# A change to a kernel

A Trainium2 kernel in raw Bass. Each change is traced through the code before it is run; then its result is given, and at the end why.

## The inputs

The reference program's inputs, by name, type and shape:

~~~text
x: float32 [8, 2048, 128]
adj: int32 [8, 2048, 2048]
L0_gnn_W1: float32 [8, 128, 32]
L0_gnn_a1: float32 [8, 64]
L0_gnn_W2: float32 [256, 128]
L0_gnn_a2: float32 [256]
L1_gnn_W_self: float32 [128, 128]
L1_gnn_b_self: float32 [128]
L1_gnn_W_neigh: float32 [128, 128]
L1_gnn_b_neigh: float32 [128]
L1_gnn_gamma: float32 [128]
L1_gnn_beta: float32 [128]
L2_gnn_W: float32 [128, 128]
L2_gnn_a: float32 [64, 1]
L3_gnn_W: float32 [128, 128]
L3_gnn_B: float32 [128, 128]
~~~

## The kernel

This version passes the check below. Parts that the changes do not touch are left out, as marked.

~~~python
from contextlib import ExitStack
import concourse.bass as bass
from concourse import mybir
ALU = mybir.AluOpType
ACT = mybir.ActivationFunctionType
AX = mybir.AxisListType.X
F8 = mybir.dt.float8e4
F32, BF16, F16 = mybir.dt.float32, mybir.dt.bfloat16, mybir.dt.float16
U8, I8, U32, I32 = mybir.dt.uint8, mybir.dt.int8, mybir.dt.uint32, mybir.dt.int32
P = 128
EPS = 1e-5
SLOPE = 0.2
# ... lines 13 to 15 left out
ONE8 = 56
# ... lines 17 to 27 left out
def build(nc, x, adj, W1, a1, W2, a2, Wself, bself, Wneigh, bneigh, gamma, beta, WC, aC, W3, B3, out):
    B, N, F = x.shape
    T = N // P
    LA = Layer("gat_heads", W1.shape[0], W1.shape[2], 1)
# ... lines 32 to 34 left out
    KW = N + KEYS
    SP3 = 3 * F + 2
    ROUNDS = B * T * N // KEYS
    SHARE = 2 * T // LA.H
# ... lines 39 to 45 left out
    with ExitStack() as ctx:
        def sb(name, shape, dt=F32):
            return ctx.enter_context(nc.sbuf_tensor(name, shape, dt))
        def sem(name):
            return ctx.enter_context(nc.semaphore(name))
        A = sb("A", [P, T, N], U8)
        AT = sb("AT", [P, T, N], U8)
# ... lines 53 to 64 left out
        Pbuf = sb("Pbuf", [P, 2, N])
        Rb = sb("Rb", [P, 2, N])
        hT = sb("hT", [P, 2, 2, P])
        iota = sb("iota", [P, N], F16)
# ... lines 69 to 72 left out
        before = sb("before", [T, T + 1])
        selfidx = sb("selfidx", [P, T])
        tmpi = sb("tmpi", [P, T], I32)
# ... lines 76 to 80 left out
        for L in (LA, LB, LC):
            Wf[L] = dict(cat=sb(L.name + "_cat", [P, L.KB, L.H * L.D + 2 * L.H]),
                         f1=sb(L.name + "_f1", [P, L.KB, L.H]), f2=sb(L.name + "_f2", [P, L.KB, L.H]))
        Wsn = sb("Wsn", [P, 2, F])
        W3s = sb("W3s", [P, 2, F])
        rowsb = sb("rowsb", [P, 4, F])
        deg = sb("deg", [P, T])
        lone = sb("lone", [P, T])
        lone_before = sb("lone_before", [P, T])
        selfkey = sb("selfkey", [P, T])
        aii = sb("aii", [P, T])
        small = sb("small", [P, 5, T])
        pooled = sb("pooled", [P, 2, F])
        count = sb("count", [P, 2, 1])
        stats = sb("stats", [P, T, 6])
        f2c = sb("f2c", [P, T, 16])
        Rc = sb("Rc", [P, T, 8])
        q = sb("q", [P, T, 8])
        d = sb("d", [P, T, 8])
        hsum = sb("hsum", [P, LA.H * LA.C])
        hpart = sb("hpart", [P, LA.H * LA.C])
        cmax = sb("cmax", [8, 1])
        cdiag = sb("cdiag", [8, 8])
        rden = sb("rden", [P, T])
        mdeg = sb("mdeg", [T, 2])
        mdegi = sb("mdegi", [T, 2], I32)
        cumf = sb("cumf", [1, T + 1])
        cum = sb("cum", [1, B * (T + 1)], I32)
# ... lines 109 to 115 stand in the diff
        stage_bf = Pbuf[:, 0, :].bitcast(BF16).rearrange("p (u n) -> p u n", u=2)
        PS3 = WHbuf[:, 0:T * SP3 // 2].bitcast(BF16).rearrange("p (t c) -> p t c", t=T)
        A8 = AT[:, :, :].bitcast(F8)
        Y = xcbuf[:, 0:T * F].rearrange("p (t f) -> p t f", t=T)
        Pflat = Pbuf[:, :, :].rearrange("p u n -> p (u n)")
        rest = Pbuf[:, 0, :].rearrange("p (t f) -> p t f", t=T)
        tiles_P = [Pbuf[:, 0, :], Pbuf[:, 1, :]]
        free_P = {LA: 2 * T, LB: 2, LC: 2 * T}
        marks = [half[:, k * (N // 4):(k + 1) * (N // 4)].bitcast(I32)
                 for half in (Hn2[:, :, :].rearrange("p t f -> p (t f)"), Pbuf[:, 0, :]) for k in range(4)]
        V = {L: [buffer[:, :, :].rearrange("p t f -> p (t f)").bitcast(BF16)[:, 0:T * 2 * L.G].rearrange("p (t x) -> p t x", t=T)
                 for buffer in pair] for L, pair in ((LA, (X2, Hn)), (LC, (X, Hn)))}
        def WH(L):
            at = T * LB.C if L is LC else 0
            return WHbuf[:, at:at + T * L.H * L.C].rearrange("p (t h c) -> p t h c", t=T, h=L.H)
        ps = ctx.enter_context(nc.psum_tensor("ps", [P, 8, 512], F32))
        psb = ps[:, :, :].rearrange("p b c -> p (b c)").bitcast(BF16).rearrange("p (b c) -> p b c", b=4)
# ... lines 133 to 139 stand in the diff
        rrows = nc.dram_tensor("rrows", [3, 8, N], F32, kind="Internal").ap()
        w_in = sem("w_in")
        w_fold = sem("w_fold")
        cchain = sem("cchain")
        consts = sem("consts")
        ready = sem("ready")
        settled = sem("settled")
        zero_in = sem("zero_in")
        x_in = sem("x_in")
        x1_out = sem("x1_out")
        bytes_out = sem("bytes_out")
        x1_in = sem("x1_in")
        A_in = sem("A_in")
        h0_out = sem("h0_out")
# ... lines 154 to 160 stand in the diff
        dg_done = sem("dg_done")
        deg_ps = sem("deg_ps")
        cum_ps = sem("cum_ps")
        lv = sem("lv")
        ln = [dict(root=sem(f"ln{k}_root"), st=sem(f"ln{k}_stats"), v=sem(f"ln{k}_chain"), h=sem(f"ln{k}_done")) for k in range(5)]
        S = {L: {k: sem(f"{L.name}_{k}") for k in (
            "T",
            "hT",
            "W",
            "ev",
            "row",
            "v",
            "hs",
            "hsc",
            "cb",
            "exp",
            "rst",
            "rin0", "rin1",
            "p",
            "pe",
            "sg",
            "sv",
            "sa",
            "e",
            "pv",
        )} for L in (LA, LB, LC)}
        tab_in = sem("tab_in")
        keyed = sem("keyed")
# ... lines 189 to 197 left out
        M = {m: {k: sem(f"{m}_{k}") for k in ("T", "hT", "W", "ev", "y")} for m in ("sage", "pool")}
# ... lines 199 to 211 left out
        def plain(eng):
            eng.wait_ge(ready, 1)
        def settle(eng):
            eng.sem_inc(settled, 1)
# ... lines 216 to 225 left out
        def pipeline(eng, load, heads_of, beside, middle, last_layer):
# ... lines 227 to 229 left out
            if B > 1:
                load(1, False)
                heads_of(1, False)
            if B > 2:
                with eng.Fori(0, B - 2) as b:
# ... lines 235 to 238 left out
            if B > 1:
                beside(B - 1, B - 2)
                middle(B - 2, False)
                last_layer(B - 2, None, False)
            beside(None, B - 1)
            middle(B - 1, True)
            last_layer(B - 1, None, True)
        block = ctx.enter_context(nc.Block())
        @block.sync
        def _(sp):
# ... lines 249 to 260 left out
            for dst, src in loads:
                sp.dma_start(dst, src).then_inc(w_in, 16)
# ... lines 263 to 265 left out
            def of(array, n):
                return array[bass.ds(n, 1)].rearrange("o p c -> (o p) c")
            def tile_of(buffer, t):
                return buffer[:, bass.ds(t, 1), :].rearrange("p o c -> p (o c)")
            def flat(buffer):
                return buffer[:, :, :].rearrange("p t f -> p (t f)")
            def exponentials(L, li, b):
                s = S[L]
                plain(sp)
                sp.wait_ge(s["exp"], b * EXPS[L] + 1)
                sp.dma_start(rrows[li, 0:L.H, :], f1row[0:L.H, :]).then_inc(s["rst"], 16)
                plain(sp)
                sp.wait_ge(s["rst"], b * 16 + 16)
                settle(sp)
            def head_rows(L, li, b, h, u):
                s = S[L]
                plain(sp)
                sp.wait_ge(s["sg"], (b * L.H + h) * T + T)
                settle(sp)
                src = rrows[li, bass.ds(h, 1), :].rearrange("o n -> (o n)")
                sp.dma_start(Rb[:, u, :], src.partition_broadcast(P)).then_inc(s[f"rin{u}"], 16)
            def store_lists(b, t):
                lo = sp.value_load(cum[0:1, bass.ds(b * (T + 1) + t, 1)], min_val=0, max_val=ROUNDS)
                hi = sp.value_load(cum[0:1, bass.ds(b * (T + 1) + t + 1, 1)], min_val=0, max_val=ROUNDS)
                with sp.Fori(lo, hi) as r:
                    plain(sp)
                    sp.wait_ge(idx_ready, r + 1)
                    sp.dma_start(lists[bass.ds(r, 1)].rearrange("o p k -> (o p) k"), found_idx[:, :]).then_inc(list_in, 16)
            def head_lists(lists_of, pair, u):
                graph, start, count = lists_of
                for k in range(count // 2) if u == 0 else range(count // 2, count):
                    store_lists(graph, pair * count + (start + k))
            def load(b, alone):
                with sp.Fori(0, T // 2) as tt:
# ... lines 300 to 316 stand in the diff
                    head_rows(LA, 0, b, u, u)
                plain(sp)
                sp.wait_ge(lv, b * LV_CHAIN + LV_CHAIN)
# ... lines 320 to 326 stand in the diff
                    for u in range(2):
                        head_lists(lists_of, hh, u)
                        head_rows(LA, 0, b, hh * 2 + (u + 2), u)
                    spill(hh)
                for u in range(2):
                    head_lists(lists_of, LA.H // 2 - 1, u)
                spill(LA.H // 2 - 1)
                plain(sp)
                sp.wait_ge(S[LA]["pe"], b * (LA.H * T) + LA.H * T + free_P[LA])
                sp.wait_ge(h0_out, b * 16 + 16)
                settle(sp)
                sp.dma_start(flat(Hn), h0).then_inc(h0_in, 16)
                if not alone:
                    restore(b, b)
            def beside(b, other):
                if b is None:
                    restore(other + 1, other)
                    return
                exponentials(LB, 1, b)
                sp.dma_start(Rb[:, 0, :], rrows[1, 0, :].partition_broadcast(P)).then_inc(S[LB]["rin0"], 16)
                if other is not None:
                    store_lists(b, LIST_LB)
                plain(sp)
                sp.wait_ge(ln[1]["h"], b * T + T)
                sp.dma_start(of(h1, b), flat(Hn)).then_inc(x1_out, 16)
                sp.dma_start(of(x1, b), flat(X)).then_inc(x1_out, 16)
                if other is not None:
                    plain(sp)
                    sp.wait_ge(maxima, b)
                    settle(sp)
                sp.dma_start(table[1:N + 1, :].rearrange("(t p) f -> p t f", p=P), Hn[:, :, :]).then_inc(tab_in, 16)
# ... lines 358 to 364 stand in the diff
                sp.wait_ge(out_done, after * 16)
                sp.wait_ge(S[LA]["pe"], latest * (LA.H * T) + LA.H * T + free_P[LA])
                settle(sp)
                sp.dma_start(flat(Hn2), of(h1, after - 1)).then_inc(x1_in, 16)
                sp.dma_start(flat(X2), of(x1, after - 1)).then_inc(x1_in, 16)
            def middle(b, alone):
                with sp.Fori(0, T) as t:
                    sp.dma_start(tile_of(AT, t), of(bytes_AT, b * T + t)).then_inc(AT_in, 16)
                exponentials(LC, 2, b)
                for u in range(2):
                    head_rows(LC, 2, b, u, u)
                for pair in range(LC.H // 2):
                    for u in range(2):
                        if not alone:
                            head_lists((b + 1, *LIST_LC), pair, u)
                        if pair < LC.H // 2 - 1:
                            head_rows(LC, 2, b, pair * 2 + u + 2, u)
                plain(sp)
# ... lines 383 to 389 stand in the diff
                    sp.wait_ge(S[LC]["pe"], b * (LC.H * T) + LC.H * T + free_P[LC])
                    settle(sp)
                    load(following, False)
                plain(sp)
                sp.wait_ge(x_done, b + 1)
                sp.dma_start(out[bass.ds(b, 1)].rearrange("o (t p) f -> p (o t) f", p=P), X2[:, :, :]).then_inc(out_done, 16)
            sp.sem_inc(out_done, 16)
            pipeline(sp, load, heads_of, beside, middle, last_layer)
            sp.wait_ge(out_done, B * 16 + 16)
        @block.gpsimd
        def _(pool):
            built = [0]
            def c(ins):
                built[0] += 1
                ins.then_inc(cchain, 1)
                pool.wait_ge(cchain, built[0])
            c(pool.memset(ones[:, :], 1.0))
            c(pool.memset(shiftq[:, :], GQ))
            c(pool.memset(shiftd[:, :], GD))
            c(pool.memset(eps[:, :], EPS))
            c(pool.memset(zero_row[:, :], 0.0))
            c(pool.memset(base[:, :], 0.0))
            c(pool.affine_select(out=ident[:, :], in_=ones[:, :], compare_op=ALU.is_equal, fill=0.0, base=0,
                                 pattern=[[-1, P]], channel_multiplier=1))
            c(pool.affine_select(out=before[:, :], in_=ones[0:T, 0:T + 1], compare_op=ALU.is_gt, fill=0.0, base=0,
                                 pattern=[[1, T + 1]], channel_multiplier=-1))
            c(pool.tensor_copy(identb[:, :], ident[:, :]))
            c(pool.affine_select(out=offdiag[:, :], in_=ones[:, :], compare_op=ALU.not_equal, fill=0.0, base=0,
                                 pattern=[[-1, P]], channel_multiplier=1))
            numbers = Rb[:, 0, :].bitcast(I32)
            c(pool.iota(numbers, [[1, N]], base=1, channel_multiplier=0))
# ... lines 421 to 423 left out
            def greater(v, a, b):
                v(pool.tensor_tensor(b, b, a, ALU.subtract))
                settle(pool)
                v(pool.tensor_scalar(b, b, 3.0e38, 0.0, ALU.min, ALU.max))
                v(pool.tensor_tensor(a, a, b, ALU.add))
            def fetch(r, slot):
                plain(pool)
                pool.wait_ge(list_in, r * 16 + 32)
                pool.dma_start(idx[:, slot, :], lists[bass.ds(r, 1)].rearrange("o p k -> (o p) k")).then_inc(idx_in[slot], 16)
            def rows_of(fetched, slot, dst):
                plain(pool)
                pool.wait_ge(idx_in[slot], fetched * 16)
                settle(pool)
# ... lines 437 to 440 left out
            def number(b, t):
                return pool.value_load(cum[0:1, bass.ds(b * (T + 1) + t, 1)], min_val=0, max_val=ROUNDS)
            def tile(b, t, last):
# ... lines 444 to 447 left out
                    plain(pool)
                    pool.wait_ge(idx_in[1], lo * 16 + 16)
                pool.sem_inc(merged, MERGE)
                with pool.Fori(lo + 1, hi) as r:
                    if last:
                        fetch(r, 1)
                    rows_of(r + 1 if last else r, 1, G)
                    v = Chain(pool, merged, r * MERGE, MERGE)
                    for half in range(2):
                        plain(pool)
                        for k in range(half * KEYS // 2, (half + 1) * KEYS // 2):
                            pool.wait_ge(got[k], r * 16 + 16)
                        if half == 1 and not last:
                            fetch(r + 1, 1)
                        part = slice(half * KEYS // 2, (half + 1) * KEYS // 2)
                        greater(v, best[:, part, :], G[:, part, :])
                    v.end()
                    settle(pool)
                if not last:
                    fetch(hi, 0)
                v = Chain(pool, tree, (b * T + t) * TREE, TREE)
                for width in (4, 2, 1):
                    greater(v, best[:, 0:width, :], best[:, width:2 * width, :])
                settle(pool)
                v(pool.tensor_copy(Agg[:, bass.ds(t, 1), :].rearrange("p o f -> p (o f)"), best[:, 0, :]))
                v.end()
                if not last:
# ... lines 475 to 495 stand in the diff
                plain(act)
                act.wait_ge(ln[k]["v"], b * LN_CHAIN + 5)
                act.activation(small[:, 4, :], small[:, 4, :], ACT.Sqrt, bias=eps[:, 0:1], scale=1.0 / F).then_inc(ln[k]["root"], 1)
                plain(act)
                act.wait_ge(ln[k]["v"], (b + 1) * LN_CHAIN)
                with act.Fori(0, T) as t:
                    act.activation(dst[:, bass.ds(t, 1), :], src[:, bass.ds(t, 1), :], func,
                                   bias=small[:, 1, bass.ds(t, 1)], scale=small[:, 0, bass.ds(t, 1)]).then_inc(ln[k]["h"], 1)
            def prepare(L, b):
                s = S[L]
                with act.Fori(0, T // 2) as tt:
                    for u in range(2):
                        n = b * T + tt * 2 + u
                        plain(act)
                        act.wait_ge(s["T"], n + 1)
                        act.wait_ge(s["W"], n + 1)
                        act.activation(hT[:, u, 0:L.KB, :], ps[:, u, 0:L.KB * P].rearrange("p (k c) -> p k c", k=L.KB),
                                       ACT.Copy).then_inc(s["hT"], 1)
                    for u in range(2):
                        n = b * T + tt * 2 + u
                        plain(act)
                        act.wait_ge(s["W"], n + 3)
                        for k, row in enumerate((f1row, f2row)):
                            act.activation(row[0:L.H, bass.ds(tt * (2 * P) + u * P, P)],
                                           ps[0:L.H, 4 + u, k * P:(k + 1) * P], ACT.Copy).then_inc(s["row"], 1)
                plain(act)
                act.wait_ge(s["v"], b * PREP_CHAIN[L] + 4)
                act.activation(f1row[0:L.H, :], f2row[0:L.H, :], ACT.Exp, bias=shiftq[0:L.H, 0:1], scale=1.0).then_inc(s["exp"], 1)
                plain(act)
                act.wait_ge(s["v"], b * PREP_CHAIN[L] + 7)
                act.activation(q[:, :, 0:L.H], f2c[:, :, 0:L.H], ACT.Exp, bias=shiftq[:, 0:1], scale=1 - SLOPE).then_inc(s["exp"], 1)
                act.activation(d[:, :, 0:L.H], f2c[:, :, 0:L.H], ACT.Exp, bias=shiftd[:, 0:1], scale=SLOPE).then_inc(s["exp"], 1)
                if L is not LB:
                    plain(act)
                    act.wait_ge(s["v"], b * PREP_CHAIN[L] + 9)
                    act.activation(Rc[:, :, 0:L.H], f2c[:, :, L.H:2 * L.H], ACT.Exp, bias=shiftq[:, 0:1], scale=1.0).then_inc(s["exp"], 1)
                plain(act)
                act.wait_ge(s["hs"], b + 1)
                act.activation(hsum[:, 0:L.H * L.C], ps[:, 6, 0:L.H * L.C], ACT.Copy).then_inc(s["hsc"], 1)
            def elu_exp(L, n, h):
                plain(act)
                act.wait_ge(S[L]["pv"], n * POST[L] + MINNED[L] + 2 * POST[L])
                E = xc[:, :, h * L.D:(h + 1) * L.D] if L is LA and isinstance(h, int) else \
                    xc[:, :, bass.ds(h * L.D, L.D)] if L is LA else xcbuf[:, T * F:2 * T * F]
                act.activation(E, E, ACT.Exp).then_inc(S[L]["e"], 1)
            def rounded(L, m, u, k):
# ... lines 542 to 547 left out
                act.activation(v, Zs.rearrange("p (t g c) -> p t g c", t=T, g=2), ACT.Copy).then_inc(s["sa"], 1)
            def signs(L, b, h, u, following, ended):
                s, n = S[L], b * L.H + h
                hs = slice(h, h + 1) if isinstance(h, int) else bass.ds(h, 1)
                plain(act)
                act.wait_ge(s[f"rin{u}"], b * (L.H // 2 * 16) + (h - u) * 8 + 16)
                for jb in range(T):
                    plain(act)
                    act.wait_ge(s["pe"], n * T + (jb + 1 + 2 * T - RING))
                    act.activation(marks[(u * T + jb) % RING].bitcast(I8), Rb[:, u, :], ACT.Sign,
                                   bias=q[:, jb, hs], scale=-1.0).then_inc(s["sg"], 1)
# ... lines 559 to 564 left out
            def heads(L, b):
# ... lines 566 to 568 left out
                settle(act)
                with act.Fori(0, L.H // 2 - 1) as hh:
                    signs(L, b, hh * 2 + 1, 1, True, True)
                    signs(L, b, hh * 2 + 2, 0, True, True)
# ... lines 573 to 575 left out
            def sage_operands(b):
                s = M["sage"]
                with act.Fori(0, T // 2) as tt:
# ... lines 579 to 581 left out
                    act.activation(hT[:, :, :, :], ps[:, 6, :].rearrange("p (u k c) -> p u k c", u=2, k=2),
                                   ACT.Copy).then_inc(s["hT"], 2)
            def operands(m, b, results, following=None):
                with act.Fori(0, T // 2) as tt:
                    if following is not None:
                        cast(following, tt)
                    for u in range(2):
                        n = b * T + tt * 2 + u
                        plain(act)
                        act.wait_ge(M[m]["T"], n + 1)
                        act.wait_ge(M[m]["W"], n + 1)
                        act.activation(hT[:, u, :, :], ps[:, u, 0:2 * P].rearrange("p (k c) -> p k c", k=2),
                                       ACT.Copy).then_inc(M[m]["hT"], 1)
                    if results:
                        for u in range(2):
                            plain(act)
                            act.wait_ge(M[m]["W"], b * T + tt * 2 + (u + 3))
                            act.activation(Y[:, bass.ds(tt * 2 + u, 1), :],
                                           ps[:, 2 + u, 0:F].rearrange("p (o f) -> p o f", o=1), ACT.Copy).then_inc(M[m]["ev"], 1)
            def store_lists(b, t):
                lo = act.value_load(cum[0:1, bass.ds(b * (T + 1) + t, 1)], min_val=0, max_val=ROUNDS)
                hi = act.value_load(cum[0:1, bass.ds(b * (T + 1) + t + 1, 1)], min_val=0, max_val=ROUNDS)
                with act.Fori(lo, hi) as r:
                    plain(act)
                    act.wait_ge(idx_ready, r + 1)
                    act.dma_start(lists[bass.ds(r, 1)].rearrange("o p k -> (o p) k"), found_idx[:, :]).then_inc(list_in, 16)
            def cast(b, tt):
                for u in range(2):
                    n = b * T + tt * 2 + u
# ... lines 611 to 620 stand in the diff
            def heads_of(b, alone):
                norm(0, b, X, Hn, ACT.Relu)
                prepare(LA, b)
                plain(act)
                act.wait_ge(lv, b * LV_CHAIN + LV_CHAIN)
                settle(act)
                plain(act)
                act.wait_ge(h0_out, b * 16 + 16)
                if not (alone or (isinstance(b, int) and b == 1)):
                    act.wait_ge(out_done, b * 16)
                settle(act)
                heads(LA, b)
            def beside(b, other):
                if b is not None:
                    prepare(LB, b)
                if other is not None:
                    sage_operands(other)
                    norm(4, other, Y, Y, ACT.Identity)
                    norm(2, other, X2, Hn2, ACT.Relu)
                if b is not None:
                    elu_exp(LB, b, 0)
                    norm(1, b, X, Hn, ACT.Relu)
            def middle(b, alone):
                prepare(LC, b)
                plain(act)
                act.wait_ge(tab_in, (b + (1 if alone else 2)) * 16)
                act.wait_ge(x1_out, (b + (1 if alone else 2)) * 32)
                settle(act)
                heads(LC, b)
            def last_layer(b, following, alone):
                norm(3, b, X2, Hn2, ACT.Relu)
                plain(act)
                act.wait_ge(ln[3]["h"], b * T + T)
                act.activation(PS3[:, :, 0:F], Hn2[:, :, :], ACT.Copy).then_inc(part, 1)
                for k in (1, 2):
                    plain(act)
                    act.wait_ge(rest_done, b * 2 + k)
                    act.activation(PS3[:, :, k * F:(k + 1) * F], rest, ACT.Copy).then_inc(part, 1)
                if not alone:
                    store_lists(b + 1, LIST_L3)
# ... lines 661 to 667 stand in the diff
                act.sem_inc(S[L]["sg"], 2 * T)
            for m in ("sage", "pool"):
                act.sem_inc(M[m]["hT"], 2)
            act.sem_inc(M["pool"]["ev"], 2)
            act.sem_inc(list_in, 16)
            act.wait_ge(ready, 1)
            pipeline(act, load, heads_of, beside, middle, last_layer)
        @block.vector
        def _(dve):
            def statistics(k, b, src):
                settle(dve)
                with dve.Fori(0, T) as t:
                    dve.bn_stats(stats[:, bass.ds(t, 1), :].rearrange("p o c -> p (o c)"),
                                 src[:, bass.ds(t, 1), :].rearrange("p o c -> p (o c)")).then_inc(ln[k]["st"], 1)
                moments(k, b)
            def moments(k, b):
                deviations(k, b)()
            def deviations(k, b):
                plain(dve)
                dve.wait_ge(ln[k]["st"], (b + 1) * T)
                v = Chain(dve, ln[k]["v"], b * LN_CHAIN, LN_CHAIN)
                mean_e, m2_e, mean_o, m2_o = (stats[:, :, i] for i in (1, 2, 4, 5))
                v(dve.tensor_tensor(small[:, 2, :], mean_e, mean_o, ALU.add))
                v(dve.tensor_tensor(small[:, 3, :], mean_e, mean_o, ALU.subtract))
                v(dve.tensor_tensor(small[:, 4, :], m2_e, m2_o, ALU.add))
                v(dve.scalar_tensor_tensor(small[:, 3, :], small[:, 3, :], F / 4, small[:, 3, :], ALU.mult, ALU.mult))
                v(dve.tensor_tensor(small[:, 4, :], small[:, 4, :], small[:, 3, :], ALU.add))
                def inverse():
# ... lines 696 to 701 left out
            def prepare(L, b):
                s, wh = S[L], WH(L)
                settle(dve)
                with dve.Fori(0, T // 2) as tt:
                    for u in range(2):
# ... lines 707 to 709 left out
                        dve.tensor_copy(wh[:, bass.ds(tt * 2 + u, 1), :, 0:L.D].rearrange("p o h d -> p (o h) d"),
                                        ps[:, 2 + u, 0:L.H * L.D].rearrange("p (h d) -> p h d", h=L.H)).then_inc(s["ev"], 1)
                        dve.tensor_copy(f2c[:, bass.ds(tt * 2 + u, 1), 0:2 * L.H].rearrange("p o h -> p (o h)"),
# ... lines 713 to 739 left out
            def weigh(L, slot, loaded, h, hn, between=()):
# ... lines 741 to 743 left out
                for jb in range(T):
                    plain(dve)
                    dve.wait_ge(s["pe"], hn * T + (jb + 1))
                    dve.scalar_tensor_tensor(tiles_P[jb % 2], Rb[:, slot, :], q[:, jb, h], AT[:, jb, :],
# ... lines 748 to 751 left out
            def split(L, m, h, u, k):
# ... lines 753 to 756 left out
                if k == 0:
                    hs = slice(h, h + 1) if isinstance(h, int) else bass.ds(h, 1)
# ... lines 759 to 764 left out
            def mask(L, hn, u, between=()):
                s = S[L]
                for jb in range(T):
                    k = u * T + jb
                    A32 = AT[:, jb, :].bitcast(I32)
# ... lines 770 to 776 left out
            def finish_head(L, h, hn, lone):
# ... lines 778 to 783 left out
                hsl = slice(h, h + 1) if isinstance(h, int) else bass.ds(h, 1)
                hs = hsum[:, h * C:(h + 1) * C] if isinstance(h, int) else hsum[:, bass.ds(h * C, C)]
# ... lines 786 to 797 left out
                at = slice(h * D, (h + 1) * D) if isinstance(h, int) else bass.ds(h * D, D)
# ... lines 799 to 835 left out
            def heads(L, b, lone, lists=None):
                def head(h, pair, u, following, ended):
# ... lines 838 to 841 left out
                    if lists:
                        graph, start, count = lists
                        share = range(count // 2) if u == 0 else range(count // 2, count)
                        beside += list_tiles(graph, [pair * count + (start + k) for k in share], END_AT + 1)
# ... lines 846 to 851 left out
                settle(dve)
                with dve.Fori(0, L.H // 2 - 1) as hh:
                    head(hh * 2 + 1, hh, 1, True, True)
                    head(hh * 2 + 2, hh + 1, 0, True, True)
# ... lines 856 to 860 left out
            def list_tile(b, t):
                lo = []
                def number(t):
                    settle(dve)
                    return dve.value_load(cum[0:1, bass.ds(b * (T + 1) + t, 1)], min_val=0, max_val=ROUNDS)
                def keys():
                    v = Chain(dve, keyed, (b * T + t) * 3, 3)
                    v(dve.scalar_tensor_tensor(key[:, 0:N], A[:, bass.ds(t, 1), :].rearrange("p o n -> p (o n)"), 0.0, iota[:, :],
                                               ALU.is_gt, ALU.mult))
                    block_keys = key[:, bass.ds(t * P, P)]
                    v(dve.tensor_tensor(block_keys, block_keys, offdiag[:, :], ALU.mult))
                    v(dve.tensor_copy(key[:, N:N + 1], selfkey[:, bass.ds(t, 1)]))
                    v.end()
                    dve.sem_inc(removed, 1)
# ... lines 875 to 877 left out
                def other_rounds():
                    with dve.Fori(lo[0] + 1, number(t + 1)) as r:
# ... lines 880 to 884 left out
            def greatest(r):
                settle(dve)
# ... lines 887 to 893 left out
                settle(dve)
# ... lines 895 to 905 left out
                w = Wf[L]
                for k in range(L.KB):
                    for e, dst in ((0, w["f1"]), (1, w["f2"])):
                        wv = w["cat"][:, k, 0:L.H * L.D].rearrange("p (h d) -> p h d", h=L.H)
                        pv = prod[:, 0:L.H * L.D].rearrange("p (h d) -> p h d", h=L.H)
                        vec = av[:, :, e, :] if L is not LC else av[:, 0:1, e, :].broadcast_to([P, L.H, L.D])
                        f(dve.tensor_tensor(pv, wv, vec, ALU.mult))
                        f(dve.tensor_reduce(dst[:, k, :], pv, AX, ALU.add))
                    f(dve.tensor_copy(w["cat"][:, k, L.H * L.D:L.H * L.D + L.H], w["f2"][:, k, :]))
                    f(dve.tensor_copy(w["cat"][:, k, L.H * L.D + L.H:], w["f1"][:, k, :]))
            f(dve.tensor_tensor(rowsb[:, 0, :], rowsb[:, 0, :], rowsb[:, 1, :], ALU.add))
            for L in (LA, LB, LC):
                dve.sem_inc(S[L]["ev"], 4)
                dve.sem_inc(S[L]["pv"], 2 * POST[L])
            dve.sem_inc(at_done, 2)
            f(dve.memset(key[:, N:KW], 0.0))
            f(dve.memset(lone[:, :], 0.0))
            f(dve.memset(cumf[:, :], 0.0))
            dve.sem_inc(M["sage"]["ev"], 2)
            dve.sem_inc(pool_v, 2 * POOL_CHAIN)
            dve.memset(keys8[:, :], 0.0).then_inc(ready, 1)
            dve.wait_ge(ready, 1)
            def take(b, tt):
                for u in range(2):
                    n = b * T + tt * 2 + u
                    plain(dve)
                    dve.wait_ge(at_ps, n + 3)
# ... lines 933 to 940 stand in the diff
            def load(b, alone):
                with dve.Fori(0, T // 2) as tt:
                    take(b, tt)
            def heads_of(b, alone):
                plain(dve)
                dve.wait_ge(x_in, (b + 1) * T * 16)
                statistics(0, b, X)
                v = Chain(dve, lv, b * LV_CHAIN, LV_CHAIN)
                plain(dve)
                dve.wait_ge(dg_done, (b + 1) * T)
                v(dve.tensor_copy(lone_before[:, :], lone[:, :]))
                v(dve.tensor_reduce(aii[:, :], Dg, AX, ALU.add))
                v(dve.tensor_scalar(lone[:, :], deg[:, :], 0.0, None, ALU.is_equal))
                v(dve.tensor_tensor(aii[:, :], deg[:, :], aii[:, :], ALU.subtract))
                v(dve.scalar_tensor_tensor(selfkey[:, :], aii[:, :], 0.0, selfidx[:, :], ALU.is_equal, ALU.mult))
                plain(dve)
                dve.wait_ge(deg_ps, b + 1)
                v(dve.tensor_reduce(mdeg[:, 0:1], ps[0:T, 6, 0:P], AX, ALU.max))
                v(dve.tensor_scalar(mdegi[:, 0:1], mdeg[:, 0:1], float(KEYS - 1), None, ALU.add))
                v(dve.tensor_scalar(mdegi[:, 1:2], mdegi[:, 0:1], 3, None, ALU.arith_shift_right))
                v(dve.tensor_scalar(mdeg[:, 1:2], mdegi[:, 1:2], 2.0, None, ALU.max))
                prepare(LA, b)
                plain(dve)
                dve.wait_ge(cum_ps, b + 1)
                v(dve.tensor_scalar(cumf[:, :], ps[0:1, 5, 0:T + 1], base[:, 0:1], None, ALU.add))
                v(dve.tensor_copy(cum[:, bass.ds(b * (T + 1), T + 1)], cumf[:, :]))
                v(dve.tensor_copy(base[:, :], cumf[:, T:T + 1]))
                v.end()
                if not (alone or (isinstance(b, int) and b == 1)):
                    plain(dve)
                    dve.wait_ge(out_done, b * 16)
                heads(LA, b, lone, (b, *(LIST_ALL if alone else LIST_LA)))
            def sage_sums(b, p):
                plain(dve)
                dve.wait_ge(M["sage"]["W"], b * T + (2 * p + 4))
                dve.tensor_tensor(Y[:, 2 * p:2 * p + 2, :], ps[:, 7, 0:2 * F].rearrange("p (t f) -> p t f", t=2),
                                  rowsb[:, 0:1, :].broadcast_to([P, 2, F]), ALU.add).then_inc(M["sage"]["ev"], 2)
            def sage_statistics(b, p):
                plain(dve)
                dve.wait_ge(M["sage"]["ev"], b * T + (2 * p + 4))
# ... lines 981 to 1002 left out
            def joined(b):
                v = Chain(dve, M["sage"]["y"], b * 3, 3)
# ... lines 1005 to 1013 left out
            def middle(b, alone):
# ... lines 1015 to 1018 left out
                dve.wait_ge(x1_out, (b + (1 if alone else 2)) * 32)
                if alone:
# ... lines 1021 to 1023 left out
            def last_layer(b, following, alone):
# ... lines 1025 to 1032 left out
                if not alone:
                    for work in list_tile(b + 1, LIST_L3):
                        work()
                with dve.Fori(0, T // 2) as tt:
# ... lines 1037 to 1048 left out
                v = Chain(dve, M["pool"]["y"], b, 1)
                plain(dve)
                dve.wait_ge(M["pool"]["ev"], (b + 1) * T + 2)
# ... lines 1052 to 1055 left out
        def _(pe):
            def prepare(L, b, source, arrived, alone=False):
                s, w = S[L], Wf[L]
                W = L.H * L.D + 2 * L.H
# ... lines 1060 to 1062 left out
                if L is LC:
                    plain(pe)
                    pe.wait_ge(S[LB]["pv"], (b + (2 if alone else 3)) * POST[LB] + 3)
# ... lines 1066 to 1096 left out
            def sage_turned(b, p):
                s = M["sage"]
# ... lines 1099 to 1104 left out
            def sage_product(b, p):
                s = M["sage"]
# ... lines 1107 to 1140 left out
            def head(L, hn, u):
# ... lines 1142 to 1144 left out
                for jb in range(T):
                    k = u * T + jb
                    v = V[L][u][:, jb, :]
                    greater = marks[k % RING].bitcast(F8)
                    plain(pe)
                    pe.wait_ge(s["p"], hn * T + (jb + 1))
                    settle(pe)
                    for i in range(T):
                        if jb == 0 and i % (T // 2) == 0:
                            plain(pe)
                            pe.wait_ge(s["pv"], (hn + 1) * POST[L] + (1 + i // (T // 2)))
                            settle(pe)
# ... lines 1157 to 1163 left out
            def heads(L, b):
                plain(pe)
                pe.wait_ge(S[L]["v"], (b + 1) * PREP_CHAIN[L])
                settle(pe)
                with pe.Fori(0, L.H // 2) as hh:
                    for u in range(2):
                        head(L, b * L.H + hh * 2 + u, u)
            def square(m, b, weights, following=None):
                s = M[m]
                for tt in range(T // 2):
                    if m == "pool":
                        for u in range(2):
# ... lines 1176 to 1178 left out
                            settle(pe)
# ... lines 1180 to 1205 left out
            pe.sem_inc(at_ps, 2)
            for L in (LA, LB, LC):
                pe.sem_inc(S[L]["W"], 2)
                pe.sem_inc(S[L]["pe"], free_P[L])
            for m in ("sage", "pool"):
                pe.sem_inc(M[m]["W"], 2)
            pe.wait_ge(ready, 1)
            def transposed(b, tt, u):
                n = b * T + tt * 2 + u
                plain(pe)
                pe.wait_ge(bf_done, n + 1)
                pe.wait_ge(at_done, n + 2)
                for jb in range(T):
                    ins = pe.transpose(psb[:, 3, jb * P:(jb + 1) * P], stage_bf[:, u, jb * P:(jb + 1) * P], identb[:, :])
                ins.then_inc(at_ps, 1)
            def load(b, alone):
                with pe.Fori(0, T // 2) as tt:
                    for u in range(2):
                        transposed(b, tt, u)
            def heads_of(b, alone):
                plain(pe)
                pe.wait_ge(at_done, b * T + (T + 2))
                settle(pe)
                pe.transpose(ps[0:T, 6, 0:P], deg[:, :], ident[:, :]).then_inc(deg_ps, 1)
# ... lines 1230 to 1232 left out
                settle(pe)
# ... lines 1234 to 1244 left out
            def middle(b, alone):
                prepare(LC, b, Hn2, ln[2]["h"], alone)
                heads(LC, b)
            def last_layer(b, following, alone):
# ... lines 1249 to 1251 left out
                pe.wait_ge(A_in, (b + 1) * (T * 16))
                square("pool", b, W3s, following)
            pipeline(pe, load, heads_of, beside, middle, last_layer)
_INS = ["x", "adj", "L0_gnn_W1", "L0_gnn_a1", "L0_gnn_W2", "L0_gnn_a2", "L1_gnn_W_self", "L1_gnn_b_self", "L1_gnn_W_neigh",
        "L1_gnn_b_neigh", "L1_gnn_gamma", "L1_gnn_beta", "L2_gnn_W", "L2_gnn_a", "L3_gnn_W", "L3_gnn_B"]
def kernel(**inputs):
# ... lines 1258 to 1262 left out
    for name in _INS:
        a = np.ascontiguousarray(inputs[name])
        arrays["in_" + name] = a
        args.append(nc.dram_tensor("in_" + name, a.shape, mybir.dt.from_np(a.dtype), kind="ExternalInput").ap())
    out = nc.dram_tensor("out", inputs["x"].shape, F32, kind="ExternalOutput").ap()
# ... lines 1268 to 1270 left out
~~~

## The check

Each version is built for the chip and then run in the instruction-level simulator with its race detector on. The run must end, and the outputs must be finite and agree with the reference within bounds. A version can fail by a data race, a semaphore race, a deadlock, NaN or inf, wrong values, a read of memory that it has not written, or a refusal by the build. The simulator fills memory that was never written with NaN and refuses most reads of bytes that still belong to an earlier tile. The race detector takes semaphore waits and drains, with what follows from them, as order. Queue order serves between TensorE's matmuls and transposes, except in the row-tile case below; on another engine it does not order a compute instruction's write after an earlier compute instruction's read, whatever the distance. It also counts as data races, when nothing orders them, two engines on one PSUM bank and 32-partition quadrant, reads included; two matmuls from different row tiles of one tiling mode into one bank and quadrant; and two Pool instructions in which different Q7 cores both read or both write the same 16 partitions, the cores being counted from each operand's start partition. A wait on an engine's compute instruction covers its earlier compute instructions. Most reads of SBUF or PSUM bytes last written under another tensor's name are refused, padding included.

## Change 1, to the kernel above

~~~diff
--- before.py
+++ after.py
@@ -109,7 +109,6 @@
         base = sb("base", [1, 1])
         keys8 = sb("keys8", [P, KEYS])
         found_idx = sb("found_idx", [P, KEYS], U32)
-        stage_i32 = Rb[:, :, :].bitcast(I32)
         f1row, f2row = Pbuf[0:8, 0, :], Pbuf[0:8, 1, :]
         xc = xcbuf[:, :].rearrange("p (t c) -> p t c", t=T)
         Dg = xcbuf[:, T * F:T * F + T * F // 2].bitcast(BF16).rearrange("p (t c) -> p t c", t=T)
@@ -133,7 +132,7 @@
         table = nc.dram_tensor("table", [N + 1, F], F32, kind="Internal").ap()
         x1 = nc.dram_tensor("x1", [B, P, T * F], F32, kind="Internal").ap()
         h1 = nc.dram_tensor("h1", [B, P, T * F], F32, kind="Internal").ap()
-        bytes_A = nc.dram_tensor("bytes_A", [B * T, P, N], U8, kind="Internal").ap()
+        bytes_A = nc.dram_tensor("bytes_A", [B * T, P, N], F8, kind="Internal").ap()
         bytes_AT = nc.dram_tensor("bytes_AT", [B * T, P, N], U8, kind="Internal").ap()
         lists = nc.dram_tensor("lists", [ROUNDS + 2, P, KEYS], U32, kind="Internal").ap()
         h0 = nc.dram_tensor("h0", [P, T * F], F32, kind="Internal").ap()
@@ -154,7 +153,7 @@
         h0_in = sem("h0_in")
         AT_in = sem("AT_in")
         adj_in = [sem("adj_in0"), sem("adj_in1")]
-        cast_done = sem("cast_done")
+        narrowed = [sem("narrowed0"), sem("narrowed1")]
         bf_done = sem("bf_done")
         at_ps = sem("at_ps")
         at_done = sem("at_done")
@@ -300,17 +299,34 @@
                     for u in range(2):
                         rows = x[bass.ds(b, 1), bass.ds(tt * (2 * P) + u * P, P), :].rearrange("o p f -> (o p) f")
                         sp.dma_start(tile_of(X, tt * 2 + u), rows).then_inc(x_in, 16)
+                def pair(tt):
+                    for u in range(2):
                         plain(sp)
-                        sp.wait_ge(cast_done, b * T + tt * 2 + (u + 1))
-                        src = adj[bass.ds(b, 1), bass.ds(tt * (2 * P) + u * P, P), :].rearrange("o p n -> (o p) n")
-                        sp.dma_start(stage_i32[:, u, :], src).then_inc(adj_in[u], 16)
+                        sp.wait_ge(narrowed[u], b * (T // 2 * 16) + tt * 16 + 16)
+                        if not alone:
+                            sp.wait_ge(adj_in[u], b * (T // 2 * 16) + tt * 16)
+                        elif not isinstance(tt, int):
+                            sp.wait_ge(adj_in[u], tt * 16)
+                        settle(sp)
+                        sp.dma_start(tile_of(A, tt * 2 + u), of(bytes_A, b * T + (tt * 2 + u)).bitcast(U8)).then_inc(adj_in[u], 16)
+                if not alone:
+                    plain(sp)
+                    sp.wait_ge(keyed, b * (3 * T) - 3)
+                    settle(sp)
+                pair(0)
+                with sp.Fori(1, T // 2 - 1) as tt:
+                    pair(tt)
+                if not alone:
+                    plain(sp)
+                    sp.wait_ge(keyed, b * (3 * T))
+                    settle(sp)
+                pair(T // 2 - 1)
             def heads_of(b, alone):
                 plain(sp)
                 sp.wait_ge(ln[0]["h"], b * T + T)
                 sp.dma_start(h0, flat(Hn)).then_inc(h0_out, 16)
                 exponentials(LA, 0, b)
                 plain(sp)
-                sp.wait_ge(cast_done, b * T + (T + 2))
                 sp.wait_ge(at_done, b * T + (T + 2))
                 settle(sp)
                 for u in range(2):
@@ -320,7 +336,6 @@
                 settle(sp)
                 def spill(hh):
                     for k in range(SHARE):
-                        sp.dma_start(of(bytes_A, b * T + hh * SHARE + k), tile_of(A, hh * SHARE + k)).then_inc(bytes_out, 16)
                         sp.dma_start(of(bytes_AT, b * T + hh * SHARE + k), tile_of(AT, hh * SHARE + k)).then_inc(bytes_out, 16)
                 lists_of = (b, *(LIST_ALL if alone else LIST_LA))
                 with sp.Fori(0, LA.H // 2 - 1) as hh:
@@ -358,7 +373,7 @@
                 plain(sp)
                 sp.wait_ge(tab_in, b * 16 + 16)
                 sp.wait_ge(x1_out, b * 32 + 32)
-                sp.wait_ge(bytes_out, b * (2 * T * 16) + 2 * T * 16)
+                sp.wait_ge(bytes_out, b * (T * 16) + T * 16)
                 settle(sp)
             def restore(after, latest):
                 plain(sp)
@@ -383,7 +398,7 @@
                 sp.wait_ge(S[LC]["pe"], b * (LC.H * T) + LC.H * T + free_P[LC])
                 settle(sp)
                 with sp.Fori(0, T) as t:
-                    sp.dma_start(tile_of(AT, t), of(bytes_A, b * T + t)).then_inc(A_in, 16)
+                    sp.dma_start(tile_of(AT, t), of(bytes_A, b * T + t).bitcast(U8)).then_inc(A_in, 16)
             def last_layer(b, following, alone):
                 if following is not None:
                     plain(sp)
@@ -475,21 +490,40 @@
                     plain(pool)
                     pool.wait_ge(idx_in[1], hi * 16)
                 settle(pool)
-            def gather(b):
+            def narrow(b, t, u):
+                rows = adj[bass.ds(b, 1), bass.ds(t * P, P), :].rearrange("o p n -> (o p) n")
+                pool.dma_start(bytes_A[bass.ds(b * T + t, 1)].rearrange("o p n -> (o p) n"), rows).then_inc(narrowed[u], 16)
+            def gather(b, ahead):
                 plain(pool)
                 pool.wait_ge(tab_in, b * 16 + 16)
                 settle(pool)
+                if ahead:
+                    with pool.Fori(0, T // 2) as tt:
+                        for u in range(2):
+                            plain(pool)
+                            pool.wait_ge(narrowed[u], (b + 2) * (T // 2 * 16) + tt * 16)
+                            settle(pool)
+                            narrow(b + 2, tt * 2 + u, u)
                 fetch(number(b, 0), 0)
                 with pool.Fori(0, T - 1) as t:
                     tile(b, t, False)
                 tile(b, T - 1, True)
                 pool.sem_inc(maxima, 1)
-            gather(0)
-            if B > 1:
-                with pool.Fori(0, B - 1) as b:
+            for b in range(min(B, 2)):
+                for t in range(T):
+                    if b * T + t >= 2:
+                        pool.wait_ge(narrowed[t % 2], (b * T + t) // 2 * 16)
+                    narrow(b, t, t % 2)
+            gather(0, B > 2)
+            if B > 3:
+                with pool.Fori(0, B - 3) as b:
                     plain(pool)
                     pool.wait_ge(M["sage"]["T"], b * T + T)
-                    gather(b + 1)
+                    gather(b + 1, True)
+            for b in range(max(B - 3, 0), B - 1):
+                plain(pool)
+                pool.wait_ge(M["sage"]["T"], b * T + T)
+                gather(b + 1, False)
         @block.scalar
         def _(act):
             def norm(k, b, src, dst, func):
@@ -611,10 +645,8 @@
                     plain(act)
                     act.wait_ge(adj_in[u], (b * (T // 2) + tt + 1) * 16)
                     act.wait_ge(at_ps, n + 1)
-                    act.activation(stage_bf[:, u, :], stage_i32[:, u, :],
+                    act.activation(stage_bf[:, u, :], A[:, bass.ds(tt * 2 + u, 1), :].rearrange("p o n -> p (o n)").bitcast(F8),
                                    ACT.Copy, accum_out=deg[:, bass.ds(tt * 2 + u, 1)]).then_inc(bf_done, 1)
-                    act.activation(A[:, bass.ds(tt * 2 + u, 1), :], stage_i32[:, u, :].rearrange("p (o n) -> p o n", o=1),
-                                   ACT.Copy, scale=float(ONE8)).then_inc(cast_done, 1)
             def load(b, alone):
                 with act.Fori(0, T // 2) as tt:
                     cast(b, tt)
@@ -661,7 +693,6 @@
                 plain(act)
                 act.wait_ge(part, b * 3 + 3)
                 operands("pool", b, True, following)
-            act.sem_inc(cast_done, 2)
             for L in (LA, LB, LC):
                 act.sem_inc(S[L]["hT"], 2)
                 act.sem_inc(S[L]["row"], 4)
@@ -933,8 +964,6 @@
                     dve.tensor_scalar(AT[:, :, bass.ds(tt * (2 * P) + u * P, P)],
                                       psb[:, 3, :].rearrange("p (j i) -> p j i", j=T), float(NEG8), None,
                                       ALU.mult).then_inc(at_done, 1)
-                    plain(dve)
-                    dve.wait_ge(cast_done, n + 3)
                     dve.scalar_tensor_tensor(Dg[:, bass.ds(tt * 2 + u, 1), :].rearrange("p o c -> p (o c)"),
                                              A[:, bass.ds(tt * 2 + u, 1), bass.ds(tt * (2 * P) + u * P, P)].rearrange("p o c -> p (o c)"),
                                              0.0, identb[:, :], ALU.is_gt, ALU.mult).then_inc(dg_done, 1)
~~~

### Trace

1. Hunks in order.
 - `stage_i32` (view of `Rb`) is removed.
 - `bytes_A` goes from U8 to F8 in DRAM.
 - `cast_done` is replaced by two semaphores `narrowed[0..1]`.
 - SP `load`: the adjacency load from `adj` is replaced by `pair(tt)`, which waits on `narrowed` and `adj_in` and copies `bytes_A` into `A`, with `keyed` waits before the first and the last pair.
 - SP `heads_of`: the `cast_done` wait goes, and `spill` loses its `bytes_A` store.
 - SP `beside`: the `bytes_out` count is halved.
 - SP `middle`: the source is bitcast to U8.
 - Pool: `narrow` is added, with its calls at the start and inside `gather(b, ahead)`; the `gather` loop is split.
 - Act `cast`: reads `A` as F8, and the write of `A` goes; the `cast_done` pre-increment goes.
 - DVE `take`: the `cast_done` wait goes.

2. Geometry. `psb` splits 8 x 512 F32 into four parts of 2048 BF16, and `psb[:, 3, :]` is viewed as `(j i)` with j=T against a destination P wide. So T = 16 and N = 2048; T//2 = 8.

3. Are the bytes in `A` the same? Before, act wrote `scale=float(ONE8)`, that is 56 for an edge. 56 is 0x38, which is 1.0 in a 4-bit-exponent, bias-7 fp8. The cast of int32 0/1 to F8 gives 0x00 or 0x38. `cast` now reads these as 0.0 and 1.0, so `stage_bf` and `deg` keep their values. The Trainium skill's DMA page allows a cast only on a DMA issued from GpSimd, and `narrow` is on `pool`. The later copies bitcast the source to U8, and the destination is U8, so SP casts nothing.

4. `narrowed` counts. At the start, n = b*T + t; for n >= 2 Pool waits `narrowed[t % 2] >= n // 2 * 16`. n=2: 16, which is n=0 done. n=17: 128, all eight of u=1 for graph 0. In `gather`, `(b + 2) * 128 + tt * 16` is everything earlier on that semaphore. One DMA is in flight per semaphore at any time. SP's wait for pair tt is `b*128 + tt*16 + 16`, met by exactly the needed increments. This closes.

5. Is every graph narrowed, and gathered once? B=4: 0 and 1 at the start, `gather(0, True)` does 2, the Fori with b=0 runs `gather(1, True)` and does 3, then b=1,2 give `gather(2, False)` and `gather(3, False)`. B=3: graph 2 in `gather(0, True)`, then gathers 1 and 2. B=1: `range(0, 0)` is empty. Closes.

6. Can SP wait for ever on `narrowed` for graph b+2? Its load lies in `last_layer(b, ...)`, and Pool issues the narrowing in `gather(b)` once `tab_in` reaches `b*16 + 16`, which SP's `beside(b, ...)` supplies earlier. Inside its loop the narrowing waits only for its own DMAs, and the `M["sage"]["T"]` wait ahead of a later `gather(b)` is met by PE's `beside(b, ...)`, earlier too. No cycle.

7. Writes of `A` over a former graph's tiles. Readers of the former graph are `keys()` and the Dg instruction on DVE, and `cast` on act. SP waits `keyed >= b*48 - 3` before pair 0: 15 tiles keyed, with the sixteenth still allowed; it then writes tiles 0..13. Before tiles 14 and 15 it waits `keyed >= b*48`. The chain base `(b * T + t) * 3` makes the count follow tile order. A wait on DVE covers the earlier Dg reads, and those lie after `at_ps`, hence after PE's `bf_done` wait, hence after act's read. DVE's `last_layer` does `list_tile(b + 1, LIST_L3)` before its take loop, so the final `keyed` wait needs nothing of this load. The value of `LIST_L3` stands in lines left out. The printed part closes.

8. Dg without `cast_done`. DVE waits `at_ps >= n + 3`; with the pre-increment of 2 this is transpose n, behind `bf_done >= n + 1`, behind act's `adj_in` wait. The read follows the write provided that act's `adj_in` wait really means the tile has landed.

9. `Rb` without the `cast_done` wait. `head_rows(LA)` now follows `at_done >= b*T + T + 2`, which lies after all of act's casts of this graph through `at_ps` and `bf_done`, and those follow act's earlier `signs` reads. DVE's earlier `weigh` reads precede its `at_done` increments. Closes.

10. `bytes_out`. `spill` runs LA.H/2 times with SHARE = 2T/LA.H, so T DMAs of 16 per graph. The new wait `b*(T*16) + T*16` agrees. `middle` reads `bytes_A` after SP itself has waited on `narrowed` for that graph. Closes.

11. `adj_in`, the count step 8 leans on. For `alone`, the trips are:
 - `pair(0)`: tt is a Python int, so no `adj_in` wait; none is needed at zero.
 - Fori tt=1: `elif not isinstance(tt, int): sp.wait_ge(adj_in[u], tt * 16)` gives 16. Pair 0 has landed.
 - Fori tt=6: 96. Pairs 0..5 have landed; then DMA 7 on each `adj_in[u]` goes out.
 - `pair(T // 2 - 1)`: tt = 7, again a Python int. `not alone` is false and `not isinstance(7, int)` is false, so no `adj_in` wait is issued.
 Does something else hold pair 7 behind pair 6? Its only wait is `narrowed[u] >= 7*16 + 16`, which speaks of Pool's DRAM-to-DRAM DMAs. SP has no wait on act's cast in this load any more: the removed `cast_done` wait used to bound it. The `keyed` waits are skipped under `alone`. So DMAs 7 and 8 can be in flight together on each `adj_in[u]`.

12. Who waits in between? Act's `cast` waits `adj_in[u] >= (b * (T // 2) + tt + 1) * 16`; for b=0, tt=6 this is 112. After 96, the next 16 can come from DMA 7, from DMA 8, or from a mixture. The Trainium skill warns of just this under why a DMA increments by 16: two DMAs in flight sharing one semaphore can fill each other's count. It also says completion is not FIFO per issuing engine, so SP's queue does not help. Act could then read tiles 12 and 13 of `A` before they have landed.

13. Is `alone` true for the first graph? The call is in lines left out. All printed calls of `load` pass False, for graph 1 and for the following ones. The True branch waits `tt * 16` without a b term, which only fits graph 0, and a False call there would ask for `keyed >= -3`. `heads_of` likewise takes `LIST_ALL if alone`. So graph 0 takes the True branch. For False loads, pair 7 waits `b*128 + 112`, which is sound.

14. Weighing. Values, `narrowed`, `keyed`, `bytes_out` and `Rb` hold in the printed lines. The fault is the last pair of the first load: act's wait for 112 can be met by either of two unordered DMAs. That holds on every schedule as a missing order, whether or not the timing shows it. The unordered read of tiles 12 and 13 follows from the same lapse, but it passes through the ambiguous wait, so a semaphore race is the forecast.

Verdict before the run: it fails with a semaphore race (chance of passing: 12 in 100).

### Result

The version failed with a semaphore race.

~~~text
SemaphoreRace: Activation (I-30548) waits for semaphore $115 adj_in0 >= 112, which can be met by SP (I-136) (incremented it to 112) and also by SP (I-155) (incremented it to 128): on hardware the wait may pass after either.
~~~

## Trying a fix

Steps 11 and 12 found it: Activation's `adj_in0 >= 112` is met by SP's tt = 6 copy (112) or its unordered tt = 7 copy (128). The repair makes the Python-int tt = 7 call wait for 112 too, on both `adj_in` semaphores.

~~~diff
--- before.py
+++ after.py
@@ -306,5 +306,5 @@
                         if not alone:
                             sp.wait_ge(adj_in[u], b * (T // 2 * 16) + tt * 16)
-                        elif not isinstance(tt, int):
+                        elif not isinstance(tt, int) or tt > 0:
                             sp.wait_ge(adj_in[u], tt * 16)
                         settle(sp)
~~~

The last call now waits for `adj_in[u] >= 112` before its copies, so 112 can only mean pairs 0 to 6. Those seven copies are issued earlier and need nothing from the eighth, so no deadlock follows; `pair(0)` still waits for nothing. The later loads already have the term. What remains is a fault in left-out lines, or one in later graphs that this early message hid. Chance of passing: 84 in 100.

The patched version passed the check.

The run confirms the repair in the simulator; the patched version was not run on a chip. It cures the fault: the seventh copy on each `adj_in[u]` must land before the eighth is issued, so the overlap of these two is given up. "`pair(0)` still waits for nothing" is false: it skips only the `adj_in` wait and still waits for `narrowed[u]` to reach 16.

## Why change 1 failed

The Trainium skill's DMA page gives the deciding rule: two DMAs in flight on one semaphore can fill each other's count, and stale data was observed on trn2. A chip could therefore let act read tile 12 early; this was not run. Before the change SP's `cast_done` wait for tile 14 was 15, which after the pre-increment of 2 means casts 0 to 12, hence tile 12 landed and read.

The trace in hindsight. Steps 11 and 12 decided it. Step 13 rested on left-out lines for the first call of `load`; the message settles it, since a False load would have waited on `adj_in0` before issuing the last copy. The cast of step 3 into F8 DRAM was not settled by the failing run, which stopped at the race; the patched version keeps `bytes_A` in F8 with the bitcasts and passed, so in the simulator that path gives values within the bounds.

To carry over. When a change removes a consumer wait that paced DMAs sharing one semaphore, check on every trip, peeled first and last ones and build-time branches such as `isinstance(tt, int)` included, that the next DMA is ordered either after the consumer's wait for the previous count, as `cast_done` ordered it, or after the full count of the DMAs which that wait counts, as the patch orders it.
